# Adapter linear layer, top-two gated experts, and summed quantized projection

A Trainium2 kernel in raw Bass, and a series of changes to it. Each change is traced through the code, then its result is given.

The kernel runs in phases. The first transposes the input and `W0` on the tensor engine, splits operands into `F32R` high parts and low remainders on the scalar, vector and pool engines, and adds a per-sequence LoRA product for eight groups of 256 tokens. The second gates two of eight adapters for each 128-token tile, and the third multiplies by a weight that is a scaled sum of quantized experts. That sum is built in the background: the sync queue streams expert blocks into the four slots of `ring`, and the vector queue adds them into `w3_sum`. Explicit semaphores order the queues: loads raise theirs by 16, compute instructions by 1, and loop iterations wait for counts scaled by the loop index.

## The inputs

The reference program's inputs, by name, type and shape:

~~~text
x: float32 [32, 64, 1024]
itok_B_0_23: int32 [32]
itok_B_0_7: int32 [32]
itok_B_0_31: int32 [32]
condB_scale: float32 [32]
itok_Bx4096x4096_0_255: int32 [32, 1024, 1024]
condB_wscale: float32 [32]
itok_Bx4096_0_255: int32 [32, 1024]
condB_bscale: float32 [32]
_lenS: int32 [32]
L0_cond_W: float32 [1024, 1024]
L0_cond_b: float32 [1024]
L0_cond_lora_As: float32 [32, 1024, 16]
L0_cond_lora_Bs: float32 [32, 16, 1024]
L1_cond_W: float32 [1024, 1024]
L1_cond_Wr: float32 [8, 1024]
L1_cond_A: float32 [8, 16, 1024]
L1_cond_B: float32 [8, 1024, 16]
L2_cond_weights: float32 [32, 64, 64]
L2_cond_biases: float32 [32, 1, 64]
L3_cond_weight: float32 [1024, 1024]
L3_cond_bias: float32 [1024]
~~~

## The kernel

This version passes the check below. Parts that the changes do not touch are left out, as marked.

~~~python
from contextlib import ExitStack
import concourse.bass as bass
from concourse import mybir
F32 = mybir.dt.float32
F32R = mybir.dt.float32r
I32 = mybir.dt.int32
U32 = mybir.dt.uint32
ALU = mybir.AluOpType
ACT = mybir.ActivationFunctionType
AX_X = mybir.AxisListType.X
ds = bass.ds
P = 128
BATCH, SEQ, D = 32, 64, 1024
T = BATCH * SEQ
KT = D // P
TT = T // P
GT = 256
NG = T // GT
GB = GT // SEQ
R = 16
NE = 8
ER = NE * R
AW = ER + NE
NB = 512
NQ = 32
HB = 4
HALF = HB * P
RING = 4
UP_Q = NQ * HB
# ... lines 30 to 35 left out
LANG_BIAS = 5.0
SCALING = 2.0
assert L0_Q + L1_UP * 2 * L1_QT == UP_Q and L0_Q + TT * (L1_QT + L3_QT) == 2 * UP_Q
def program(nc, x, scale, wscale, bscale, len_s, slot_id, lang_id, subj_id, wq, bq,
            W0, b0, lora_A, lora_B, W1, Wr, A1, B1, w2, bias2, W3, b3, y):
    w3_upper = nc.dram_tensor("w3_upper", (HALF, D), F32, kind="Internal").ap()
# ... lines 42 to 45 left out
    with ExitStack() as ctx:
        def sb(name, shape, dt=F32, where=ctx):
            return where.enter_context(nc.sbuf_tensor(name, shape, dt))
        def sem(name):
            return ctx.enter_context(nc.semaphore(name))
# ... lines 51 to 72 left out
        ps = ctx.enter_context(nc.psum_tensor("ps", [P, 8, NB], F32))
        def banks(b):
            return ps[:, b:b + 2, :].rearrange("p b n -> p (b n)")
        def tiles(b):
            return ps[:, b:b + 2, :].rearrange("p b (k n) -> p (b k) n", n=P)
# ... lines 78 to 87 left out
        def load_q(eng, block, expert, half):
            r0 = half * HALF + block * P
            eng.dma_start(ring[:, block, :], wq[ds(expert, 1), r0:r0 + P, :]
                          .rearrange("a p n -> p (a n)")).then_inc(ring_ld[block], 16)
        def stream_q(eng, it, per, n0, js, half):
            for j in js:
                eng.wait_ge(sum_done, it * per + (n0 + j + RING + 1))
                load_q(eng, j % RING, it * (per // RING) + (n0 - half * UP_Q + j + RING) // RING, half)
        def add_q(it, per, n0, js, half):
            for j in js:
                s = j % RING
                nc.vector.wait_ge(ring_ld[s], it * (4 * per) + 16 * ((n0 + j) // RING + 1))
                nc.vector.wait_ge(sum_done, it * per + (n0 + j + 1))
                expert = it * (per // RING) + (n0 - half * UP_Q + j) // RING
                nc.vector.scalar_tensor_tensor(
                    out=w3_sum[:, s, :], in0=ring[:, s, :], scalar=coef[:, ds(expert, 1)],
                    in1=w3_sum[:, s, :], op0=ALU.mult, op1=ALU.add).then_inc(sum_done, 1)
        class Prep:
            def __init__(self, name, rows, slots, strided=False):
                self.rows, self.slots, self.strided = rows, slots, strided
                self.ld = [sem(f"{name}_ld{d}") for d in range(slots)]
                self.ident = sem(f"{name}_ident")
                self.tp = sem(f"{name}_tp")
                self.hi = sem(f"{name}_hi")
                self.lo = sem(f"{name}_lo")
            def load(self, eng, i, src):
                part = slice(0, src.shape[0])
                eng.dma_start(self.rows[part, i % self.slots, :], src).then_inc(self.ld[i % self.slots], 16)
            def arrived(self, eng, i):
                eng.wait_ge(self.ld[i % self.slots], 16 * (i // self.slots + 1))
            def add_identity(self, eng, i, n):
                self.arrived(eng, i)
                diag = self.rows[:, i % self.slots, n * P:(n + 1) * P]
                nc.gpsimd.tensor_tensor(diag, diag, ident[:], ALU.add).then_inc(self.ident, 1)
            def transpose(self, i, pair):
                rows = self.rows[:, i % self.slots, :]
                for k in range(KT):
                    src = rows[:, k::KT] if self.strided else rows[:, k * P:(k + 1) * P]
                    last = nc.tensor.transpose(banks(2 * pair)[:, k * P:(k + 1) * P], src, ident[:])
                last.then_inc(self.tp, 1)
            def high(self, i, pair, c0, n=P):
                nc.scalar.wait_ge(self.tp, i + 1)
                nc.scalar.activation(w_hi[:, :, c0:c0 + n], tiles(2 * pair)[:, :, 0:n], ACT.Copy)\
                  .then_inc(self.hi, 1)
            def low(self, i, pair, c0, n=P):
                nc.vector.wait_ge(self.hi, i + 1)
                nc.vector.tensor_tensor(w_lo[:, :, c0:c0 + n], tiles(2 * pair)[:, :, 0:n],
                                        w_hi[:, :, c0:c0 + n].bitcast(F32), ALU.subtract).then_inc(self.lo, 1)
# ... lines 136 to 139 left out
        def split_x1_hi(it, d):
            if not (isinstance(it, int) and it == 0 and d == 0):
                nc.scalar.wait_ge(base_mm, it * 2 + d)
            nc.scalar.activation(x1_hi[:, d, :, :], act[:, :, ds(it * 2 * P + d * P, P)], ACT.Copy)\
              .then_inc(x1_hi_d, 1)
        def split_x1_lo(eng, it, d):
            eng.wait_ge(x1_hi_d, it * 2 + (d + 1))
            eng.tensor_tensor(x1_lo[:, d, :, :], act[:, :, ds(it * 2 * P + d * P, P)],
                              x1_hi[:, d, :, :].bitcast(F32), ALU.subtract).then_inc(x1_lo_d, 1)
        CUTS = (0, 388, 776, AW + D)
        PIECES = [(CUTS[i], CUTS[i + 1], max(CUTS[i], AW)) for i in range(3)]
# ... lines 151 to 164 left out
        GS = 11
        gap_exp = sem("gap_exp")
        def exp_gap(it, d):
            nc.scalar.wait_ge(gs, it * (2 * GS) + (d * GS + 5))
            nc.scalar.activation(e_gap[:], gap[:], ACT.Exp).then_inc(gap_exp, 1)
        def gating(it, d, add):
            base = it * (2 * GS) + d * GS
            step = lambda n: nc.vector.wait_ge(gs, base + n)
            nc.vector.wait_ge(h1_mm, it * 2 + (d + 1))
            nc.vector.tensor_tensor(logit[:], ps[:, 3 * d, ER:AW],
                                    lang_bias[:, ds(it * 2 + d, 1), :].rearrange("p a e -> p (a e)"),
                                    ALU.add).then_inc(gs, 1)
            step(1)
            add(0)
            nc.vector.max(top[:], logit[:]).then_inc(gs, 1)
            step(2)
            add(1)
            nc.vector.max_index(top_i[:], top[:], logit[:]).then_inc(gs, 1)
            step(3)
            nc.vector.tensor_copy(top_f[:], top_i[:, 0:2]).then_inc(gs, 1)
            nc.vector.tensor_tensor(gap[:], top[:, 1:2], top[:, 0:1], ALU.subtract).then_inc(gs, 1)
            nc.vector.wait_ge(gap_exp, it * 2 + (d + 1))
            nc.vector.tensor_scalar(e_sum[:], e_gap[:], 1.0, None, ALU.add).then_inc(gs, 1)
            step(6)
            nc.vector.reciprocal(g_w[:, 0:1], e_sum[:]).then_inc(gs, 1)
            step(7)
            nc.vector.tensor_tensor(g_w[:, 1:2], g_w[:, 0:1], e_gap[:], ALU.mult).then_inc(gs, 1)
            step(8)
            for i in range(2):
                last = nc.vector.tensor_scalar(g_one[:, i, :], iota8[:], top_f[:, i:i + 1], g_w[:, i:i + 1],
                                               ALU.is_equal, ALU.mult)
            last.then_inc(gs, 1)
            step(9)
            nc.vector.tensor_tensor(gate[:, :, 0], g_one[:, 0, :], g_one[:, 1, :], ALU.add).then_inc(gs, 1)
            step(10)
            nc.vector.tensor_tensor(hg.rearrange("p (e r) -> p e r", e=NE),
                                    ps[:, 3 * d, 0:ER].rearrange("p (e r) -> p e r", e=NE),
                                    gate[:].to_broadcast([P, NE, R]), ALU.mult).then_inc(gs, 1)
        def l1_piece(d, i, ks=range(KT)):
            c0, c1, f = PIECES[i]
            xh, xl = x1_hi[:, d, :, :], x1_lo[:, d, :, :]
            for k in ks:
                for n, (a, b) in enumerate(((xh, w_hi), (xl, w_hi), (xh, w_lo))):
                    last = nc.tensor.matmul(ps[:, 3 * d + i, 0:c1 - c0], a[:, k, :], b[:, k, c0:c1],
                                            start=(k == 0 and n == 0),
                                            stop=(i == 0 and k == KT - 1 and n == 2))
            return last
        with ExitStack() as ph:
# ... lines 213 to 220 left out
            consts = h_own[:].rearrange("p b s -> p (b s)")
            scale_bc, wscale_bc, len_bc, len_f, lang_bc = (consts[:, n * NQ:(n + 1) * NQ] for n in range(5))
            len_bc, lang_bc = len_bc.bitcast(I32), lang_bc.bitcast(I32)
            lang_tt = sb("lang_tt", [P, TT, 1], F32, ph)
            same = sb("same", [P, 2 * GB], F32, ph)
            PAIRS = KT // 2
            HBANK = 6
            Y = [(4, 5, 7)[o % 3] for o in range(KT)]
            x_ld = [sem(f"x_ld{d}") for d in range(2)]
            A_ld, B_ld = sem("A_ld"), sem("B_ld")
            consts_ld, rows_ld = sem("consts_ld"), sem("rows_ld")
            len_d = sem("len_d")
            cst = sem("cst")
            dve_s = sem("dve_s")
            A_hi_d, A_lo_d, B_hi_d, B_lo_d = sem("A_hi_d"), sem("A_lo_d"), sem("B_hi_d"), sem("B_lo_d")
            xtp = sem("xtp")
            xhi_d, xlo_d = sem("xhi_d"), sem("xlo_d")
            x_used = sem("x_used")
            h_mm, h_own_d, h_hi_d, h_lo_d = sem("h_mm"), sem("h_own_d"), sem("h_hi_d"), sem("h_lo_d")
            w3_s0 = sem("w3_s0")
            y_mm = sem("y_mm")
            prep0 = Prep("w0", stage, RING, strided=True)
            PAIR0 = (2, 0, 1, 0, 1, 0, 1, 0)
            prep1 = Prep("w1", rows_in, 2)
            SEQ1 = ("A", 0, 1, 2, 3, 4, 5, 6, "R", 7, "B")
            PAIR1 = (0, 1, 0, 1, 0, 1, 0, 1, 3, 2, 3)
            ITEM_R, ITEM_B = SEQ1.index("R"), SEQ1.index("B")
            B1_raw = B_raw[:].rearrange("p (e j r) -> p e j r", e=NE, j=KT)
            b_by_j = rows_in[:, ITEM_B % 2, :].rearrange("p (j e r) -> p j e r", j=KT, e=NE)
            b1_ld, b_perm = sem("b1_ld"), sem("b_perm")
            LG = NG - 1
            ADDS1 = (3, 1, 2, 2, 2, 2, 2, 1, 1, 0)
            assert sum(ADDS1) == L0_QG + RING
            block = ph.enter_context(nc.Block())
            @block.sync
            def _(sp):
                def load_x(g):
                    for d in range(2):
                        sp.dma_start(rows_in[:, d, :], x_rows[ds(g * GT + d * P, P), :]).then_inc(x_ld[d], 16)
                def load_adapters(g):
                    for b in range(GB):
                        s = sp.value_load(slot_row[0:1, ds(g * GB + b, 1)], min_val=0, max_val=lora_A.shape[0] - 1)
                        sp.dma_start(A_raw[:, b, :], lora_A_v[ds(s, 1), :, :].rearrange("a p n -> p (a n)"))\
                          .then_inc(A_ld, 16)
                        for copy in range(2):
                            r0 = copy * GB * R + b * R
                            sp.dma_start(B_raw[r0:r0 + R, :], lora_B[ds(s, 1), :, :].rearrange("a r n -> (a r) n"))\
                              .then_inc(B_ld, 16)
                def load_w0(n):
                    if n >= RING:
                        sp.wait_ge(prep0.tp, n - RING + 1)
                    prep0.load(sp, n, W0[n * P:(n + 1) * P, :])
# ... lines 273 to 293 left out
                stream_q(sp, 0, L0_QG, L0_N0, range(10, L0_QG), 0)
                with sp.Fori(1, LG - 1) as g:
                    stream_q(sp, g, L0_QG, L0_N0, range(5), 0)
                    sp.wait_ge(A_lo_d, g + 1)
# ... lines 298 to 302 left out
                    stream_q(sp, g, L0_QG, L0_N0, range(10, L0_QG), 0)
                stream_q(sp, LG - 1, L0_QG, L0_N0, range(5), 0)
                sp.wait_ge(A_lo_d, LG)
                sp.wait_ge(B_lo_d, LG)
                load_adapters(LG)
                stream_q(sp, LG - 1, L0_QG, L0_N0, range(5, 10), 0)
                sp.wait_ge(xtp, NG * PAIRS)
                free_q = 0
                for i, what in enumerate(SEQ1):
# ... lines 312 to 319 left out
                    if i == 1:
                        stream_q(sp, LG - 1, L0_QG, L0_N0, range(10, L0_QG), 0)
                    if i >= 1:
                        more_q = min(ADDS1[i - 1], L0_QG + RING - free_q)
                        stream_q(sp, LG, L0_QG, L0_N0, range(free_q, free_q + more_q), 0)
                        free_q += more_q
                    if i == 1:
# ... lines 327 to 330 left out
            def _(pool):
# ... lines 332 to 349 left out
                def split_A(g):
                    pool.wait_ge(A_hi_d, g + 1)
                    raw = A_raw[:].rearrange("p b (k r) -> p k b r", k=KT)
                    for copy in range(2):
                        cols = slice(copy * GB * R, (copy + 1) * GB * R)
                        hi = A_hi[:, :, cols].bitcast(F32).rearrange("p k (b r) -> p k b r", b=GB)
                        lo = A_lo[:, :, cols].rearrange("p k (b r) -> p k b r", b=GB)
                        last = nc.gpsimd.tensor_tensor(lo, raw, hi, ALU.subtract)
                    last.then_inc(A_lo_d, 1)
                def split_B(g):
                    pool.wait_ge(A_lo_d, g + 1)
                    pool.wait_ge(B_hi_d, g + 1)
                    low = slice(GB * R, P)
                    nc.gpsimd.tensor_tensor(B_st[low, :], B_raw[low, :], B_st[low, :].bitcast(F32),
                                            ALU.subtract).then_inc(B_lo_d, 1)
# ... lines 365 to 371 left out
                with pool.Fori(0, NG - 1) as g:
                    pool.wait_ge(B_lo_d, g + 1)
                    split_A(g + 1)
                    split_B(g + 1)
                pool.wait_ge(B_lo_d, NG)
                for i, what in enumerate(SEQ1):
                    if isinstance(what, int):
                        prep1.add_identity(pool, i, what)
            @block.scalar
            def _(act_e):
                act_e.dma_start(slot_row[:], row(slot_id)).then_inc(rows_ld, 16)
                act_e.dma_start(subj_row[:], row(subj_id)).then_inc(rows_ld, 16)
                with nc.allow_non_contiguous_dma(reason="1024 values of the bias, once"):
                    act_e.dma_start(b0_col[:], b0.rearrange("(k p) -> p k", p=P)).then_inc(rows_ld, 16)
                for dst, src in ((scale_bc, scale), (wscale_bc, wscale), (len_bc, len_s), (lang_bc, lang_id)):
                    act_e.dma_start(dst, row(src).to_broadcast([P, NQ])).then_inc(consts_ld, 16)
                def split_A(g):
                    act_e.wait_ge(A_ld, g * (16 * GB) + 16 * GB)
                    raw = A_raw[:].rearrange("p b (k r) -> p k b r", k=KT)
                    for copy in range(2):
                        cols = slice(copy * GB * R, (copy + 1) * GB * R)
                        last = nc.scalar.activation(A_hi[:, :, cols].rearrange("p k (b r) -> p k b r", b=GB),
                                                    raw, ACT.Copy)
                    last.then_inc(A_hi_d, 1)
                def split_B(g):
                    act_e.wait_ge(B_ld, g * (32 * GB) + 32 * GB)
                    nc.scalar.activation(B_st[:], B_raw[:], ACT.Copy).then_inc(B_hi_d, 1)
                def split_x(g):
                    for j in range(PAIRS):
                        act_e.wait_ge(xtp, g * PAIRS + (j + 1))
                        if not (isinstance(g, int) and g == 0):
                            act_e.wait_ge(x_used, (g - 1) * PAIRS + (j + 1))
                        nc.scalar.activation(xT_hi[:, 2 * j:2 * j + 2, :].rearrange("p k t -> p (k t)"),
                                             ps[:, j, :], ACT.Copy).then_inc(xhi_d, 1)
                def out(g, o):
                    act_e.wait_ge(y_mm, g * KT + (o + 1))
                    nc.scalar.activation(act[:, o, ds(g * GT, GT)], ps[:, Y[o], 0:GT], ACT.Identity,
                                         bias=b0_col[:, o:o + 1]).then_inc(y_out, 1)
                def split_h(g):
                    act_e.wait_ge(h_own_d, g + 1)
                    nc.scalar.activation(h_hi[:], h_own[:].rearrange("p b s -> p (b s)"), ACT.Copy)\
                      .then_inc(h_hi_d, 1)
                def end_of_group(g):
                    out(g, 5)
                    split_A(g + 1)
                    out(g, 6)
                    split_x(g + 1)
                    out(g, KT - 1)
                    split_B(g + 1)
                def w0_high(n):
                    prep0.high(n, PAIR0[n], AW + n * P)
                split_x(0)
                for n in range(2):
                    w0_high(n)
                act_e.wait_ge(consts_ld, 64)
                nc.scalar.activation(len_f, len_bc, ACT.Copy).then_inc(len_d, 1)
                w0_high(2)
                split_A(0)
                w0_high(3)
                split_B(0)
                split_h(0)
                w0_high(4)
                act_e.wait_ge(rows_ld, 48)
                out(0, 0)
                out(0, 1)
                for o in range(2, 5):
                    w0_high(o + 3)
                    out(0, o)
                end_of_group(0)
                with act_e.Fori(1, LG) as g:
                    split_h(g)
                    for o in range(5):
                        out(g, o)
                    end_of_group(g)
                def w1_high(i):
                    if i == ITEM_R:
                        prep1.high(i, PAIR1[i], ER, NE)
                        act_e.wait_ge(b1_ld, 16)
                        nc.scalar.activation(b_by_j, B1_raw.rearrange("p e j r -> p j e r"), ACT.Copy)\
                          .then_inc(b_perm, 1)
                    elif i == ITEM_B:
                        act_e.wait_ge(prep1.tp, i + 1)
                        nc.scalar.activation(b1_hi[:].rearrange("q (p j) -> q j p", j=KT), tiles(2 * PAIR1[i]),
                                             ACT.Copy, scale=SCALING).then_inc(prep1.hi, 1)
                    else:
                        prep1.high(i, PAIR1[i], 0 if i == 0 else AW + SEQ1[i] * P)
                split_h(LG)
                w1_high(0)
                w1_high(1)
                out(LG, 0)
                out(LG, 1)
                for o in range(2, KT):
                    w1_high(o)
                    out(LG, o)
                act_e.wait_ge(y_out, 2 + KT)
                split_x1_hi(0, 0)
                for i in (ITEM_R, ITEM_R + 1):
                    w1_high(i)
                exp_gap(0, 0)
                w1_high(ITEM_B)
            @block.tensor
            def _(pe):
                pe.wait_ge(cst, 2)
                def transpose_x(g):
                    for d in range(2):
                        pe.wait_ge(x_ld[d], g * 16 + 16)
                    for j in range(PAIRS):
                        for k in (2 * j, 2 * j + 1):
                            for d in range(2):
                                c = (k % 2) * GT + d * P
                                last = nc.tensor.transpose(ps[:, j, c:c + P], rows_in[:, d, k::KT], ident[:])
                        last.then_inc(xtp, 1)
                def adapters(g):
                    pe.wait_ge(A_lo_d, g + 1)
                    for k in range(KT):
                        if k % 2 == 0:
                            pe.wait_ge(xlo_d, g * PAIRS + (k // 2 + 1))
                        for n, (a, b) in enumerate(((A_hi, xT_hi), (A_lo, xT_hi), (A_hi, xT_lo))):
                            last = nc.tensor.matmul(ps[:, HBANK, 0:GT], a[:, k, :], b[:, k, :],
                                                    start=(k == 0 and n == 0), stop=(k == KT - 1 and n == 2))
                    last.then_inc(h_mm, 1)
                def base(g, o):
                    pe.wait_ge(y_out, g * KT + (o + 1 if o < 2 else o))
                    cols = slice(AW + o * P, AW + (o + 1) * P)
                    for k in range(KT):
# ... lines 497 to 501 left out
                def lora(o):
                    cols = slice(o * P, (o + 1) * P)
                    nc.tensor.matmul(ps[:, Y[o], 0:GT], B_st[:, cols], h_hi[:], start=False, stop=False)
                    nc.tensor.matmul(ps[:, Y[o], 0:GT], B_st[:, cols], h_lo[:], start=False, stop=True)\
                      .then_inc(y_mm, 1)
                def wait_h(g):
                    pe.wait_ge(h_lo_d, g + 1)
                    pe.wait_ge(B_lo_d, g + 1)
                def w0_transpose(n):
                    pe.wait_ge(prep0.ident, n + 1)
                    if n in (1, 2):
                        pe.wait_ge(xlo_d, 2 * n)
                    elif n > 2:
                        pe.wait_ge(prep0.lo, n - 1)
                    prep0.transpose(n, PAIR0[n])
# ... lines 517 to 550 left out
                def w1_transpose(i):
# ... lines 552 to 555 left out
                    elif pair >= 2:
                        pe.wait_ge(y_out, LG * KT + 2 + (6 if pair == 3 else KT))
                    if what == "R":
                        prep1.arrived(pe, i)
# ... lines 560 to 566 left out
                    elif what == "B":
                        pe.wait_ge(b_perm, 1)
                    else:
                        pe.wait_ge(prep1.ident, what + 1)
                    prep1.transpose(i, pair)
                adapters(LG)
                base(LG, 0)
                w1_transpose(0)
                base(LG, 1)
                w1_transpose(1)
                wait_h(LG)
                lora(0)
                lora(1)
                for o in range(2, KT):
                    w1_transpose(o)
                    base(LG, o)
                    lora(o)
                w1_transpose(ITEM_R)
# ... lines 585 to 591 left out
            def _(dve):
                def split_x(g):
                    for j in range(PAIRS):
                        dve.wait_ge(xhi_d, g * PAIRS + (j + 1))
                        pair = slice(2 * j, 2 * j + 2)
                        nc.vector.tensor_tensor(xT_lo[:, pair, :].rearrange("p k t -> p (k t)"), ps[:, j, :],
                                                xT_hi[:, pair, :].bitcast(F32).rearrange("p k t -> p (k t)"),
                                                ALU.subtract).then_inc(xlo_d, 1)
                def own_h(g):
                    dve.wait_ge(h_mm, g + 1)
                    nc.vector.tensor_tensor(h_own[:], ps[:, HBANK, 0:GT].rearrange("p (b s) -> p b s", b=GB),
                                            own[:].to_broadcast([P, GB, SEQ]), ALU.mult).then_inc(h_own_d, 1)
                def low_h(g):
                    dve.wait_ge(h_hi_d, g + 1)
                    nc.vector.tensor_tensor(h_lo[:], h_own[:].rearrange("p b s -> p (b s)"), h_hi[:].bitcast(F32),
                                            ALU.subtract).then_inc(h_lo_d, 1)
                def add(g, a, b):
                    add_q(g, L0_QG, L0_N0, range(a, b), 0)
                def w0_low(n):
                    prep0.low(n, PAIR0[n], AW + n * P)
                split_x(0)
                for n in range(3):
                    w0_low(n)
                dve.wait_ge(consts_ld, 64)
                nc.vector.tensor_tensor(coef[:], scale_bc, wscale_bc, ALU.mult).then_inc(dve_s, 1)
                half = P // 2
                nc.vector.tensor_copy(lang_tt[0:half, :, 0], lang_bc[0:half, 0::2]).then_inc(dve_s, 1)
                nc.vector.tensor_copy(lang_tt[half:P, :, 0], lang_bc[half:P, 1::2]).then_inc(dve_s, 1)
                dve.wait_ge(len_d, 1)
                nc.vector.tensor_tensor(len_f, len_f, scale_bc, ALU.mult).then_inc(dve_s, 1)
                dve.wait_ge(dve_s, 4)
                nc.vector.reduce_sum(s0[:], len_f, AX_X).then_inc(dve_s, 1)
                w0_low(3)
                dve.wait_ge(cst, 7)
                dve.wait_ge(dve_s, 5)
                own_h(0)
                nc.vector.tensor_tensor(lang_bias[:], lang_tt[:].to_broadcast([P, TT, NE]),
                                        iota8[:].rearrange("p (a e) -> p a e", a=1).to_broadcast([P, TT, NE]),
                                        ALU.is_equal).then_inc(dve_s, 1)
                low_h(0)
                dve.wait_ge(dve_s, 6)
                nc.vector.tensor_scalar(lang_bias[:], lang_bias[:], LANG_BIAS, None, ALU.mult).then_inc(dve_s, 1)
                w0_low(4)
                w0_low(5)
# ... lines 636 to 645 left out
                add(0, 10, L0_QG)
                with dve.Fori(1, LG) as g:
                    add(g, 0, 2)
                    own_h(g)
                    add(g, 2, 3)
                    low_h(g)
                    add(g, 3, 10)
                    split_x(g + 1)
                    add(g, 10, L0_QG)
                def w1_low(i):
                    if i == ITEM_R:
                        prep1.low(i, PAIR1[i], ER, NE)
                    elif i == ITEM_B:
                        dve.wait_ge(prep1.hi, i + 1)
                        perm = "q (p j) -> q j p"
                        nc.vector.scalar_tensor_tensor(
                            out=b1_lo[:].rearrange(perm, j=KT), in0=tiles(2 * PAIR1[i]), scalar=SCALING,
                            in1=b1_hi[:].bitcast(F32).rearrange(perm, j=KT),
                            op0=ALU.mult, op1=ALU.subtract).then_inc(prep1.lo, 1)
                    else:
                        prep1.low(i, PAIR1[i], 0 if i == 0 else AW + SEQ1[i] * P)
                add(LG, 0, 2)
                own_h(LG)
                add(LG, 2, ADDS1[0])
                low_h(LG)
                added = ADDS1[0]
                for i in range(KT):
                    w1_low(i)
                    add(LG, added, added + ADDS1[i + 1])
                    added += ADDS1[i + 1]
                split_x1_lo(dve, 0, 0)
                for i in (ITEM_R, ITEM_R + 1):
                    w1_low(i)
                gating(0, 0, lambda j: None)
                w1_low(ITEM_B)
        with ExitStack() as l1:
            w2_bd = sb("w2_bd", [P, 2, P], F32, l1)
            bias_bc = sb("bias_bc", [P, 2, 1, P], F32, l1)
            hg_hi = sb("hg_hi", [P, P], F32R, l1)
# ... lines 685 to 711 left out
            def _(pool):
                def load(it, d):
                    for c in range(2):
                        s = pool.value_load(subj_row[0:1, ds(it * 4 + (2 * d + c), 1)], min_val=0,
                                            max_val=w2.shape[0] - 1)
                        part = slice(c * SEQ, (c + 1) * SEQ)
                        pool.dma_start(w2_bd[part, d, part], w2[ds(s, 1), :, :].rearrange("a c n -> (a c) n"))\
                            .then_inc(w2_ld[d], 16)
                        pool.dma_start(bias_bc[:, d, 0, part],
                                       bias2[ds(s, 1), :, :].rearrange("a b n -> (a b) n").to_broadcast([P, SEQ]))\
                            .then_inc(w2_ld[d], 16)
                def tile(it, d):
                    pool.wait_ge(w2_ld[d], it * 64 + 64)
                    nc.gpsimd.tensor_tensor(w2_bd[:, d, :], w2_bd[:, d, :], ident[:], ALU.add).then_inc(w2_d, 1)
                def reload(it, d):
                    pool.wait_ge(x3_out, it * 2 + d)
                    load(it, d)
                nc.gpsimd.memset(w2_bd[:], 0.0).then_inc(w2_zero, 1)
                pool.wait_ge(w2_zero, 1)
                load(0, 0)
                load(0, 1)
                split_x1_lo(pool, 0, 1)
                tile(0, 0)
                tile(0, 1)
                split_x1_lo(pool, 1, 0)
                last = TT // 2 - 1
                with pool.Fori(1, last) as it:
                    reload(it, 0)
                    split_x1_lo(pool, it, 1)
                    tile(it, 0)
                    reload(it, 1)
                    split_x1_lo(pool, it + 1, 0)
                    tile(it, 1)
                reload(last, 0)
                split_x1_lo(pool, last, 1)
                tile(last, 0)
                reload(last, 1)
                tile(last, 1)
            @block.scalar
            def _(act_e):
                def tile(it, d, nxt):
                    n1 = d + 1
                    if nxt:
                        split_x1_hi(*nxt)
                    if not (isinstance(it, int) and it == 0 and d == 0):
                        exp_gap(it, d)
                    act_e.wait_ge(hgt, it * 2 + n1)
                    nc.scalar.activation(hg_hi[:], ps[:, OUT2, 0:P], ACT.Copy).then_inc(hg_hi_d, 1)
                    act_e.wait_ge(y1_mm, it * 2 + n1)
                    for i, (c0, c1, f) in enumerate(PIECES):
                        piece = nc.scalar.activation(x2[:, f - AW:c1 - AW], ps[:, 3 * d + i, f - c0:c1 - c0], ACT.Copy)
                    piece.then_inc(x2_d, 1)
                tile(0, 0, (0, 1))
                tile(0, 1, (1, 0))
                with act_e.Fori(1, TT // 2 - 1) as it:
                    tile(it, 0, (it, 1))
                    tile(it, 1, (it + 1, 0))
                tile(TT // 2 - 1, 0, (TT // 2 - 1, 1))
                tile(TT // 2 - 1, 1, None)
            @block.tensor
            def _(pe):
# ... lines 773 to 782 left out
                def tile(it, d, prev):
                    n1 = d + 1
                    first_tile = isinstance(it, int) and it == 0 and d == 0
                    if not first_tile:
                        pe.wait_ge(x1_lo_d, it * 2 + n1)
                        pe.wait_ge(x2_d, it * 2 + n1)
                        l1_piece(d, 0).then_inc(h1_mm, 1)
                        l1_piece(d, 1)
                    if prev:
                        l2(*prev)
                    l1_piece(d, 2, range(6))
                    pe.wait_ge(gs, it * (2 * GS) + (d + 1) * GS)
                    pe.wait_ge(x3_out, it * 2 + n1)
                    nc.tensor.transpose(ps[:, OUT2, 0:P], hg, ident[:]).then_inc(hgt, 1)
                    last = l1_piece(d, 2, range(6, KT))
                    last.then_inc(base_mm, 1)
                    pe.wait_ge(hg_lo_d, it * 2 + n1)
                    for i, (c0, c1, f) in enumerate(PIECES):
                        for n, (a, b) in enumerate(((hg_hi, b1_hi), (hg_lo, b1_hi), (hg_hi, b1_lo))):
                            last = nc.tensor.matmul(ps[:, 3 * d + i, f - c0:c1 - c0], a[:], b[:, f - AW:c1 - AW],
                                                    start=False, stop=(n == 2), skip_group_check=(i == 0))
                    last.then_inc(y1_mm, 1)
# ... lines 805 to 811 left out
            def _(dve):
                def out_x3(it, d):
                    dve.wait_ge(l2_mm, it * 2 + (d + 1))
                    nc.vector.tensor_tensor(act[:, :, ds(it * 2 * P + d * P, P)], tiles(OUT2),
                                            bias_bc[:, d, :, :].to_broadcast([P, KT, P]), ALU.add).then_inc(x3_out, 1)
                def tile(it, d, prev, half):
                    def add(a, b):
                        if isinstance(it, int) and it == L1_UP:
                            begin = [j for j in range(d * L1_QT + a, d * L1_QT + b) if j < HB]
                            for j in begin:
                                dve.wait_ge(ring_ld[j], 16 * (UP_Q // RING + 1))
                                dve.wait_ge(up_st[j], 16)
                                nc.vector.tensor_scalar(w3_sum[:, j, :], ring[:, j, :], coef[:, 0:1], None, ALU.mult)\
                                  .then_inc(sum_done, 1)
                            a += len(begin)
                        add_q(it, 2 * L1_QT, L0_Q, range(d * L1_QT + a, d * L1_QT + b), half)
                    if isinstance(it, int) and it == 0 and d == 0:
                        add(0, 5)
                    else:
                        add(0, 3)
                        gating(it, d, lambda j: add(3 + j, 4 + j))
                    if prev:
                        out_x3(*prev)
                    add(5, 6)
                    dve.wait_ge(hg_hi_d, it * 2 + (d + 1))
                    nc.vector.tensor_tensor(hg_lo[:], ps[:, OUT2, 0:P], hg_hi[:].bitcast(F32), ALU.subtract)\
                      .then_inc(hg_lo_d, 1)
                    add(6, 8)
                def pair(it, half):
                    tile(it, 0, (it - 1, 1), half)
                    tile(it, 1, (it, 0), half)
                tile(0, 0, None, 0)
                tile(0, 1, (0, 0), 0)
                with dve.Fori(1, L1_UP) as it:
                    pair(it, 0)
                pair(L1_UP, 1)
                with dve.Fori(L1_UP + 1, TT // 2) as it:
                    pair(it, 1)
                out_x3(TT // 2 - 1, 1)
        with ExitStack() as l3:
            b3_bc = B_raw
            x3_hi, x3_lo = x1_hi, x1_lo
            y_sb = sb("y_sb", [P, 2, NB], F32, l3)
            low_rows = rows_in
            bq_i = low_rows[0:NQ, 0, :].bitcast(I32)
            bq_f = y_sb[0:NQ, :, :].rearrange("p a n -> p (a n)")
            sc_col = sb("sc_col", [NQ, 2], F32, l3)
            cb = sb("cb", [NQ, 1], F32, l3)
            cb_bc = sb("cb_bc", [NQ, P], F32, l3)
            ones = sb("ones", [NQ, P], F32, l3)
            b3_ld, b3_s, b3_mm, bq_cv, b3_out = (sem(n) for n in ("b3_ld", "b3_s", "b3_mm", "bq_cv", "b3_out"))
            x3_hi_d, x3_lo_d, y3_mm = sem("x3_hi_d"), sem("x3_lo_d"), sem("y3_mm")
# ... lines 864 to 867 left out
            ITS = TT // 2
            LOW_BANKS = (2, 4, 6, 2)
            block = l3.enter_context(nc.Block())
            @block.sync
            def _(sp):
                def store(it, d, half):
                    sp.wait_ge(y3_out, it * 2 + (half * TT + d + 3))
                    sp.dma_start(y_rows[ds(it * 2 * P + d * P, P), half * NB:(half + 1) * NB], y_sb[:, d, :])\
                      .then_inc(y3_st[d], 16)
                sp.dma_start(sc_col[:, 0:1], scale.rearrange("(n a) -> n a", a=1)).then_inc(b3_ld, 16)
                sp.dma_start(sc_col[:, 1:2], bscale.rearrange("(n a) -> n a", a=1)).then_inc(b3_ld, 16)
                sp.dma_start(bq_i, bq).then_inc(b3_ld, 16)
                sp.dma_start(b3_bc[:], row(b3).to_broadcast([P, D])).then_inc(b3_ld, 16)
                for b in range(HB):
                    sp.wait_ge(prep3.tp, b + 1)
# ... lines 883 to 902 left out
            def _(pool):
                for b in range(HB):
                    prep3.add_identity(pool, b, b)
                for b in range(HB):
                    pool.wait_ge(sum_done, 2 * UP_Q + RING - HB + b + 1)
                    diag = w3_sum[:, b, (HB + b) * P:(HB + b + 1) * P]
                    nc.gpsimd.tensor_tensor(diag, diag, ident[:], ALU.add).then_inc(low_id, 1)
            @block.scalar
            def _(act_e):
                def split(it, d, half):
                    if not (isinstance(it, int) and it == 0 and half == 0):
                        act_e.wait_ge(y3_mm, it * 2 + (half * TT + d - 1))
                    nc.scalar.activation(x3_hi[:, d, :, :], act[:, :, ds(it * 2 * P + d * P, P)], ACT.Copy)\
                      .then_inc(x3_hi_d, 1)
                for b in range(HB):
                    prep3.high(b, b, AW + b * P)
                split(0, 0, 0)
                act_e.wait_ge(b3_ld, 64)
                nc.scalar.activation(bq_f, bq_i, ACT.Copy).then_inc(bq_cv, 1)
                split(0, 1, 0)
                with act_e.Fori(1, ITS) as it:
# ... lines 924 to 927 left out
                for b in range(HB):
                    act_e.wait_ge(low_tp, b + 1)
                    o = AW + (HB + b) * P
                    nc.scalar.activation(w_hi[:, :, o:o + P], tiles(LOW_BANKS[b]), ACT.Copy)\
# ... lines 932 to 971 left out
            def _(dve):
                def split(it, d, half):
                    dve.wait_ge(x3_hi_d, it * 2 + (half * TT + d + 1))
                    nc.vector.tensor_tensor(x3_lo[:, d, :, :], act[:, :, ds(it * 2 * P + d * P, P)],
                                            x3_hi[:, d, :, :].bitcast(F32), ALU.subtract).then_inc(x3_lo_d, 1)
                def out(it, d, half):
                    dve.wait_ge(y3_mm, it * 2 + (half * TT + d + 1))
                    if not (isinstance(it, int) and it == 0 and half == 0):
                        dve.wait_ge(y3_st[d], it * 16 + 16 * half * ITS)
                    nc.vector.tensor_tensor(y_sb[:, d, :], ps[:, d, :], b3_bc[:, half * NB:(half + 1) * NB],
                                            ALU.add).then_inc(y3_out, 1)
                def tile(it, d, nxt, low=()):
                    split(*nxt)
                    if low:
                        dve.wait_ge(low_ld, 16 * (low[0] // 2 + 1))
                        for b in low:
                            dve.wait_ge(sum_done, N0 + RING + it * PER + d * L3_QT)
                            nc.vector.scalar_tensor_tensor(
                                out=w3_sum[:, b, :], in0=low_rows[:, b % 2, :], scalar=s0[:, 0:1],
                                in1=w3_sum[:, b, :], op0=ALU.add, op1=ALU.add).then_inc(low_w, 1)
                        dve.wait_ge(low_w, low[-1] + 1)
                    add_q(it, PER, N0, range(d * L3_QT, (d + 1) * L3_QT), 1)
                    out(it, d, 0)
# ... lines 995 to 998 left out
                dve.wait_ge(b3_ld, 64)
                nc.vector.tensor_tensor(cb[:], sc_col[:, 0:1], sc_col[:, 1:2], ALU.mult).then_inc(b3_s, 1)
                dve.wait_ge(b3_s, 2)
                nc.vector.tensor_scalar(cb_bc[:], ones[:], cb[:, 0:1], None, ALU.mult).then_inc(b3_s, 1)
                dve.wait_ge(b3_mm, 1)
                nc.vector.scalar_tensor_tensor(out=b3_bc[:], in0=banks(2), scalar=s0[:, 0:1], in1=b3_bc[:],
                                               op0=ALU.add, op1=ALU.add).then_inc(b3_out, 1)
                dve.wait_ge(b3_out, 1)
                LAST = ITS - 1
# ... lines 1008 to 1029 left out
_INS = ["x", "condB_scale", "condB_wscale", "condB_bscale", "_lenS", "itok_B_0_23", "itok_B_0_7",
# ... lines 1031 to 1033 left out
def kernel(**inputs):
# ... lines 1035 to 1039 left out
    for name in _INS:
        a = np.ascontiguousarray(inputs[name])
        arrays[f"in_{name}"] = a
        args.append(nc.dram_tensor(f"in_{name}", a.shape, mybir.dt.from_np(a.dtype), kind="ExternalInput").ap())
    args.append(nc.dram_tensor("out", (BATCH, SEQ, D), F32, kind="ExternalOutput").ap())
# ... lines 1045 to 1047 left out
~~~

## The check

Each version is built for the chip and then run in the instruction-level simulator with its race detector on. The run must end, and the outputs must be finite and agree with the reference within bounds. A version can fail by a data race (a PSUM bank conflict among them), a semaphore race, a deadlock, NaN or inf, wrong values, a read of memory that it has not written, or a refusal by the build. The simulator fills memory that was never written with NaN and refuses most reads of bytes that still belong to an earlier tile.

## Change 1, to the kernel above

~~~diff
--- before.py
+++ after.py
@@ -249,7 +249,7 @@
             b_by_j = rows_in[:, ITEM_B % 2, :].rearrange("p (j e r) -> p j e r", j=KT, e=NE)
             b1_ld, b_perm = sem("b1_ld"), sem("b_perm")
             LG = NG - 1
-            ADDS1 = (3, 1, 2, 2, 2, 2, 2, 1, 1, 0)
+            ADDS1 = (1, 1, 1, 2, 2, 2, 2, 2, 3, 0)
             assert sum(ADDS1) == L0_QG + RING
             block = ph.enter_context(nc.Block())
             @block.sync
@@ -664,9 +664,8 @@
                             op0=ALU.mult, op1=ALU.subtract).then_inc(prep1.lo, 1)
                     else:
                         prep1.low(i, PAIR1[i], 0 if i == 0 else AW + SEQ1[i] * P)
-                add(LG, 0, 2)
+                add(LG, 0, ADDS1[0])
                 own_h(LG)
-                add(LG, 2, ADDS1[0])
                 low_h(LG)
                 added = ADDS1[0]
                 for i in range(KT):
@@ -753,8 +752,8 @@
                     n1 = d + 1
                     if nxt:
                         split_x1_hi(*nxt)
-                    if not (isinstance(it, int) and it == 0 and d == 0):
-                        exp_gap(it, d)
+                    act_e.wait_ge(gs, it * (2 * GS) + (d * GS + 5))
+                    nc.scalar.activation(e_gap[:], gap[:], ACT.Exp).then_inc(gap_exp, 1)
                     act_e.wait_ge(hgt, it * 2 + n1)
                     nc.scalar.activation(hg_hi[:], ps[:, OUT2, 0:P], ACT.Copy).then_inc(hg_hi_d, 1)
                     act_e.wait_ge(y1_mm, it * 2 + n1)
@@ -825,18 +824,20 @@
                                   .then_inc(sum_done, 1)
                             a += len(begin)
                         add_q(it, 2 * L1_QT, L0_Q, range(d * L1_QT + a, d * L1_QT + b), half)
-                    if isinstance(it, int) and it == 0 and d == 0:
-                        add(0, 5)
+                    first = isinstance(it, int) and it == 0 and d == 0
+                    if first:
+                        add(0, 2)
                     else:
                         add(0, 3)
                         gating(it, d, lambda j: add(3 + j, 4 + j))
                     if prev:
                         out_x3(*prev)
-                    add(5, 6)
+                    if not first:
+                        add(5, 6)
                     dve.wait_ge(hg_hi_d, it * 2 + (d + 1))
                     nc.vector.tensor_tensor(hg_lo[:], ps[:, OUT2, 0:P], hg_hi[:].bitcast(F32), ALU.subtract)\
                       .then_inc(hg_lo_d, 1)
-                    add(6, 8)
+                    add(2 if first else 6, 8)
                 def pair(it, half):
                     tile(it, 0, (it - 1, 1), half)
                     tile(it, 1, (it, 0), half)
~~~

The change redistributes the adds in `ADDS1` and the first tile of the second phase, and writes out the `exp_gap` body in the scalar `tile` without its first-tile condition. Two things are to be checked: whether each `gap_exp` count awaited in `gating` stands for that tile's own `e_gap`, and whether every `sum_done` wait in `stream_q` is met by adds not depending on later loads.

`exp_gap(0, 0)` near the end of the first phase's scalar queue raises `gap_exp` to 1. With the condition gone, the scalar `tile(0, 0, (0, 1))` applies `ACT.Exp` to `gap` again and raises it to 2. `gating(0, 1)` waits for `it * 2 + (d + 1)` = 2, a count reached without that tile's own exponential.

That exponential, in `tile(0, 1, (1, 0))`, waits for `gs` at 11 + 5 = 16, which the subtraction into `gap` brings. The vector queue's next step reads `e_gap` into `e_sum` and brings 17. At 16 both are free, and no line orders the write of `e_gap` against the read. The `base_mm` wait in `split_x1_hi(1, 0)` cannot stand for the end of `gating(0, 1)`, or the kernel above would hang before `exp_gap(0, 1)`.

The new `ADDS1` holds 16 adds in its first nine entries. Sync's entry i awaits chunk `ADDS1[i - 1]`, which stands behind `w1_low(i - 2)` for i ≥ 2, so the `sum_done` waits are met. The race on `e_gap` remains, and `e_sum` can take the previous tile's ratio.

Verdict: it fails with a data race.

Result: the version failed with a data race.

~~~text
RaceCondition: Single-core race (core 0)
WRITE(e_gap) without proper synchronization with prior op READ(e_gap) which is DVE instruction #207, but this WRITE is only synchronized with DVE instructions through #206.
Prior Instruction I-3444 : DVE TensorScalarPtr wait:S[gap_exp]>=2 out=[dt.float32@e_sum_set:[[1, 128], [1, 1]]] in=[dt.float32@e_gap_set:[[1, 128], [1, 1]], 1] op0=AluOpType.add reverse0=False op1=AluOpType.bypass reverse1=False apply_transpose=False is_tensor_scalar_addr=False is_scalar_tensor_tensor=False is_tensor_tensor_scan=False negate_second_output=False  update:S[gs]++1
Current Instruction I-2936 : ACT Activation wait:S[gs]>=16 out=[dt.float32@e_gap_set:[[1, 128], [1, 1]]] in=[dt.float32@gap_set:[[1, 128], [1, 1]], 0, 1, 0] func=ActivationFunctionType.Exp  update:S[gap_exp]++1
  F
~~~

## Change 2, to the kernel above

~~~diff
--- before.py
+++ after.py
@@ -249,7 +249,7 @@
             b_by_j = rows_in[:, ITEM_B % 2, :].rearrange("p (j e r) -> p j e r", j=KT, e=NE)
             b1_ld, b_perm = sem("b1_ld"), sem("b_perm")
             LG = NG - 1
-            ADDS1 = (3, 1, 2, 2, 2, 2, 2, 1, 1, 0)
+            ADDS1 = (1, 1, 1, 2, 2, 2, 2, 2, 3, 0)
             assert sum(ADDS1) == L0_QG + RING
             block = ph.enter_context(nc.Block())
             @block.sync
@@ -664,9 +664,8 @@
                             op0=ALU.mult, op1=ALU.subtract).then_inc(prep1.lo, 1)
                     else:
                         prep1.low(i, PAIR1[i], 0 if i == 0 else AW + SEQ1[i] * P)
-                add(LG, 0, 2)
+                add(LG, 0, ADDS1[0])
                 own_h(LG)
-                add(LG, 2, ADDS1[0])
                 low_h(LG)
                 added = ADDS1[0]
                 for i in range(KT):
@@ -729,8 +728,8 @@
                 nc.gpsimd.memset(w2_bd[:], 0.0).then_inc(w2_zero, 1)
                 pool.wait_ge(w2_zero, 1)
                 load(0, 0)
+                split_x1_lo(pool, 0, 1)
                 load(0, 1)
-                split_x1_lo(pool, 0, 1)
                 tile(0, 0)
                 tile(0, 1)
                 split_x1_lo(pool, 1, 0)
@@ -825,18 +824,20 @@
                                   .then_inc(sum_done, 1)
                             a += len(begin)
                         add_q(it, 2 * L1_QT, L0_Q, range(d * L1_QT + a, d * L1_QT + b), half)
-                    if isinstance(it, int) and it == 0 and d == 0:
-                        add(0, 5)
+                    first = isinstance(it, int) and it == 0 and d == 0
+                    if first:
+                        add(0, 2)
                     else:
                         add(0, 3)
                         gating(it, d, lambda j: add(3 + j, 4 + j))
                     if prev:
                         out_x3(*prev)
-                    add(5, 6)
+                    if not first:
+                        add(5, 6)
                     dve.wait_ge(hg_hi_d, it * 2 + (d + 1))
                     nc.vector.tensor_tensor(hg_lo[:], ps[:, OUT2, 0:P], hg_hi[:].bitcast(F32), ALU.subtract)\
                       .then_inc(hg_lo_d, 1)
-                    add(6, 8)
+                    add(2 if first else 6, 8)
                 def pair(it, half):
                     tile(it, 0, (it - 1, 1), half)
                     tile(it, 1, (it, 0), half)
~~~

The change redistributes the adds in `ADDS1` and in the first tile of the second phase, and puts `split_x1_lo(pool, 0, 1)` before `load(0, 1)`. Two things are to be checked: whether `x1_hi_d` reaches 2 without the loads and `tile` calls now behind that wait, and whether every `sum_done` wait in `stream_q` is met by adds not depending on later loads.

`split_x1_hi(0, 0)` in the first phase brings `x1_hi_d` to 1, and `split_x1_hi(0, 1)`, first in the scalar `tile(0, 0, (0, 1))`, brings it to 2. What moves behind the pool's wait for 2 is `load(0, 1)`. Its four DMAs raise only `w2_ld[1]`, to 64, and the only printed waiter is the pool's own `tile(0, 1)`. Both `tile` calls follow the split in either order. The move withholds no count from another engine.

The first nine entries of `ADDS1` hold all 16 adds, and `L0_QG` is 12. Sync's entry i awaits chunk `ADDS1[i - 1]`. For i = 1 that is add 0, ahead of `own_h(LG)`; for later i it stands behind `w1_low(i - 2)`, an item two entries back. Each add uses the ring load that follows the add four earlier, which is in group `LG - 1` for adds 0 to 3 and otherwise in a lower chunk, because no chunk exceeds 3.

In the first tile `add(0, 2)` and `add(2, 8)` keep eight adds in order. The `hg_hi_d` wait between them follows `hgt`, which follows `gs` at 11 from `gating(0, 0)`, not these adds.

Verdict: it passes the check.

Result: the version passed the check.

## Change 3, on top of change 2

~~~diff
--- before.py
+++ after.py
@@ -249,7 +249,7 @@
             b_by_j = rows_in[:, ITEM_B % 2, :].rearrange("p (j e r) -> p j e r", j=KT, e=NE)
             b1_ld, b_perm = sem("b1_ld"), sem("b_perm")
             LG = NG - 1
-            ADDS1 = (1, 1, 1, 2, 2, 2, 2, 2, 3, 0)
+            ADDS1 = (2, 1, 1, 2, 2, 2, 2, 2, 2, 0)
             assert sum(ADDS1) == L0_QG + RING
             block = ph.enter_context(nc.Block())
             @block.sync
~~~

The change moves one add in `ADDS1` from the last nonzero entry to the first, which the sync and vector queues both read. Two things are to be checked: whether each `sum_done` wait in `stream_q` is met by adds that need no `prep1` load queued behind it, and whether the two adds before `own_h(LG)` find their `ring` slots filled without waiting on `h_own`.

The new `ADDS1` has 2, 1, 1 and six 2s in its first nine entries, 16 in all, and the vector queue uses just those nine. It adds 0 and 1, then 2 after `w1_low(0)`, 3 after `w1_low(1)`, and a pair after each of `w1_low(2)` to `w1_low(7)`, ending with 14 and 15. Sync takes chunk `ADDS1[i - 1]` at entry i of `SEQ1`. From i = 2 on, its wait needs adds behind `w1_low(i - 2)`, an item two entries back; entry 9 takes 14 and 15, entry 10 none. Each add uses the ring load that follows the add four earlier, which is in group `LG - 1` for adds 0 to 3 and otherwise in a lower chunk. No `prep1` load behind a wait is needed.

`L0_QG` is 12, so adds 0 and 1 of group `LG` are loaded by entries 8 and 9 of group `LG - 1`. Those lie in `stream_q(sp, LG - 1, L0_QG, L0_N0, range(5, 10), 0)`, ahead of the `SEQ1` loop. Before it stand `A_lo_d` and `B_lo_d` at 7, which group 6 brings, and its own waits concern adds of `add(g, 3, 10)`. None needs the `h_own` of group 7, so `own_h(LG)` is reached.

Verdict: it passes the check.

Result: the version passed the check.
